# A change to a kernel

A Trainium2 kernel in raw Bass. Each change is traced through the code before it is run; then its result is given, and at the end why.

## The inputs

From the reference program:

~~~python
kernel_name = 'mk_adaln_d2_jaxref_r4_310d83'
~~~

The reference program's inputs, by name, type and shape:

~~~text
L0_attn_hidden_states: float32 [4, 512, 512]
L0_attn_Wq: float32 [512, 512]
L0_attn_Wk: float32 [512, 512]
L0_attn_Wv: float32 [512, 1024]
L0_attn_Wq_exp: float32 [8, 64, 384]
L0_attn_Wk_exp: float32 [8, 64, 384]
L0_attn_Wgate: float32 [64, 4]
L0_attn_Wg: float32 [512, 1024]
L0_attn_Wo: float32 [1024, 512]
L0_ffn_router_logits: float32 [512, 8]
L0_ffn_gating_einsum: float32 [8, 2, 512, 512]
L0_ffn_linear: float32 [8, 512, 512]
L0_ffn_per_expert_scale: float32 [8]
L0_ffn_router_scale: float32 [512]
L0_c: float32 [4, 512]
L0_wmod: float32 [512, 3072]
L1_attn_Wq: float32 [512, 256]
L1_attn_Wk: float32 [512, 256]
L1_attn_Wv: float32 [512, 512]
L1_attn_Wg: float32 [512, 512]
L1_attn_Wgk1: float32 [512, 16]
L1_attn_Wgk2: float32 [16, 256]
L1_attn_bgk2: float32 [256]
L1_attn_norm_w: float32 [32]
L1_attn_Wo: float32 [512, 512]
L1_ffn_wq_gate: int32 [1408, 512]
L1_ffn_s_gate: float32 [1408]
L1_ffn_wq_up: int32 [1408, 512]
L1_ffn_s_up: float32 [1408]
L1_ffn_wq_down: int32 [512, 1408]
L1_ffn_s_down: float32 [512]
L1_c: float32 [4, 512]
L1_wmod: float32 [512, 3072]
~~~

## The kernel

This version passes the check below. Parts that the changes do not touch are left out, as marked.

~~~python
from contextlib import ExitStack
import numpy as np
import concourse.bass as bass
import concourse.mybir as mybir
from concourse.alu_op_type import AluOpType as ALU
F32 = mybir.dt.float32
BF16 = mybir.dt.bfloat16
I32 = mybir.dt.int32
F32R = mybir.dt.float32r
ACT = mybir.ActivationFunctionType
AX = mybir.AxisListType
P = 128
B, T, D = 4, 512, 512
TT = T // P
DC = D // P
EPS = 1e-5
H, DH, R, SH = 8, 64, 6, 2
# ... lines 18 to 21 left out
U = B * H
# ... lines 23 to 31 left out
HG = 2
GPH = GH // HG
HID = 1408
HC = HID // P
# ... lines 36 to 57 left out
def identity(nc, eng, ident, sem, start=0):
    eng.memset(ident[:, :], 0.0).then_inc(sem, 1)
    eng.wait_ge(sem, start + 1)
    eng.affine_select(out=ident[:, :], in_=ident[:, :], compare_op=ALU.not_equal, fill=1.0, base=0,
# ... lines 62 to 64 left out
def attention_inputs(nc, a, s, x):
    with ExitStack() as ctx:
        m = Scope(nc, ctx, "proj", s["sems"])
        two = range(2)
        hT = (s["hT"], s["hT_lo"])
# ... lines 70 to 72 left out
        NW = NQ
        raw = [m.sb(f"raw{p}", [P, DC, P]) for p in two]
        W = [[m.sb(f"W_{part}{p}", [P, DC, P], F32R) for part in ("hi", "lo")] for p in range(NW)]
# ... lines 76 to 86 left out
        Wv = [[m.sb(f"Wv_{part}{n}", [P, DC, 512], F32R) for part in ("hi", "lo")] for n in range(NV)]
        Wgate = m.sb("Wgate", [P, 2 * NR])
        RING = 4
# ... lines 90 to 104 left out
        bank = [m.ps(f"bank{i}") for i in range(RING)]
# ... lines 106 to 136 left out
        NT = len(tiles)
# ... lines 138 to 238 left out
        def _(pool):
# ... lines 240 to 245 left out
            nc.gpsimd.affine_select(out=below[:, :, :], in_=below[:, :, :], compare_op=ALU.is_ge, fill=1.0, base=0,
                                    pattern=[[-1, NR], [1, NR]], channel_multiplier=0).then_inc(below_in, 1)
            def low(n, hi, lo, whole, hi_sem, lo_sem):
                pool.wait_ge(hi_sem, n + 1)
                nc.gpsimd.tensor_tensor(lo[:, :, :], whole[:, :, :], hi[:, :, :].bitcast(F32), ALU.subtract).then_inc(lo_sem, 1)
            for c in range(NC):
                low(c, *W[c % NW], raw[c % 2], hi_ready, lo_ready)
# ... lines 253 to 256 left out
                if c in (NC - 3, NC - 2):
                    n = c - (NC - 3)
                    low(n, *Wv[n], raw_v[n], v_hi, v_lo)
# ... lines 260 to 266 left out
        def _(pe):
# ... lines 268 to 312 left out
            for i, (what, c, b) in enumerate(tiles):
# ... lines 314 to 321 left out
                passes = [(k, x, y) for k in range(DC) for x, y in ((0, 0), (1, 0), (0, 1))]
                for n, (k, x, y) in enumerate(passes):
                    if what == "v":
                        seq, t = divmod(b, TT)
                        lhsT, rhs = hT[x][:, seq, k, t * P:(t + 1) * P], Wv[c][y][:, k, :]
                    else:
                        lhsT, rhs = W[c % NW][x][:, k, :], hT[y][:, b, k, :]
                    last = nc.tensor.matmul(bank[i % RING][:, :], lhsT, rhs, start=(n == 0), stop=(n == len(passes) - 1))
# ... lines 330 to 361 left out
        def _(act):
            def high(c):
# ... lines 364 to 366 left out
                nc.scalar.copy(W[c % NW][0][:, :, :], raw[c % 2][:, :, :]).then_inc(hi_ready, 1)
# ... lines 368 to 370 left out
            def shifted(b):
                for c in range(DC):
# ... lines 373 to 378 left out
                    nc.scalar.copy(hT[0][:, b, c, :], whole[:, c, :]).then_inc(hT_hi, 1)
# ... lines 380 to 395 left out
            for i, (what, c, b) in enumerate(tiles[:FEATURE_TILES]):
# ... lines 397 to 406 left out
                if i == EXP_AT * B:
                    act.wait_ge(zero_ready, 2)
                    for dst, n in ((WqB, "Wq_exp"), (WkB, "Wk_exp")):
                        for j, pair in enumerate(PAIRS):
                            for half, r in enumerate(pair):
                                part = slice(half * DH, (half + 1) * DH)
                                to = part if n == "Wq_exp" else slice(PLACE[j][half] * DH, (PLACE[j][half] + 1) * DH)
                                act.dma_start(dst[part, :, j, to], a[f"L0_attn_{n}"][:, r].rearrange("h e d -> e h d")
# ... lines 415 to 420 left out
                nc.scalar.activation(tile[i % RING][:, :], bank[i % RING][:, :], ACT.Silu if what == "g" else ACT.Copy
# ... lines 422 to 443 left out
        def _(dve):
# ... lines 445 to 450 left out
            def take(i):
                dve.wait_ge(mm_done, i + 1)
                tile_free(dve, i)
                V.tensor_copy(tile[i % RING][:, :], bank[i % RING][:, :]).then_inc(dve_evac, 1)
# ... lines 455 to 481 left out
            def low(b):
                for c in range(DC):
                    dve.wait_ge(hT_hi, DC * b + c + 1)
                    V.tensor_tensor(hT[1][:, b, c, :], whole[:, c, :], hT[0][:, b, c, :].bitcast(F32), ALU.subtract
                                    ).then_inc(hT_low, 1)
# ... lines 487 to 508 left out
            for b in range(B):
                if b + 1 < B:
                    measured(b + 1)
                low(b)
# ... lines 513 to 582 left out
def attention(nc, a, s):
    with ExitStack() as ctx:
        m = Scope(nc, ctx, "attn", s["sems"])
        two = range(2)
# ... lines 587 to 632 left out
        fill = s["rows_x"].rearrange("(u p t) d -> u p t d", u=U, p=P)
# ... lines 634 to 652 left out
        def _(sp):
# ... lines 654 to 680 left out
            def step(i, p, u, first):
# ... lines 682 to 692 left out
                sp.dma_start(at(fill, u).rearrange("o p t d -> p (o t) d"),
# ... lines 694 to 795 left out
        def _(pe):
# ... lines 797 to 837 left out
            def values(i, p, u, first, part):
                if part == 0:
# ... lines 840 to 843 left out
                for c in (2 * part, 2 * part + 1):
                    last = nc.tensor.matmul(ps_o[:, :], v[p][:, c, :], mixedT[p][:, c, :], start=(c == 0), stop=(c == TT - 1))
                if part == 1:
# ... lines 847 to 878 left out
            for part in two:
                values(*before(U // 2, 0, U), False, part)
# ... lines 881 to 1011 left out
def project_out(nc, a, s, oT, Wo, x, out, layer, kind, stage, h=None, parts=False):
    with ExitStack() as ctx:
        m = Scope(nc, ctx, stage, s["sems"])
        two = range(2)
        KC, NT = Wo.shape[0] // P, B * TT
        RAWS, BANKS = 4, 4 if h is None else 3
        late = s["late"] if h is not None else None
        raw_w = [late[0][:, i, :] if h is not None else m.sb(f"raw_w{i}", [P, D])[:, :] for i in range(RAWS)]
        W = [m.sb(f"W_{part}", [P, KC, D], F32R) for part in ("hi", "lo")]
        o_raw = [late[3][:, 2 * i:2 * i + 2, :].rearrange("p a (c q) -> p (a c) q", q=P) if h is not None and i < 2
                 else m.sb(f"o_raw{i}", [P, KC, P])[:, :, :] for i in range(3)]
        o = [[m.sb(f"o_{part}{p}", [P, KC, P], F32R) for part in ("hi", "lo")] for p in two]
# ... lines 1024 to 1032 left out
        if h is None:
            hT = s["hT"]
        else:
            hT = m.sb("hT", [P, 2, DC, T])
# ... lines 1037 to 1058 left out
        bank = [m.ps(f"bank{i}") for i in range(BANKS)]
# ... lines 1060 to 1071 left out
        logit_bank = lambda b: ps_logit if b < B - 1 else bank[(NT + 2) % BANKS]
# ... lines 1073 to 1118 left out
        def _(pool):
# ... lines 1120 to 1127 left out
            def route_constants():
# ... lines 1129 to 1140 left out
                nc.gpsimd.affine_select(out=earlier[:, :], in_=earlier[:, :], compare_op=ALU.is_ge, fill=0.0, base=-1,
                                        pattern=[[1, P]], channel_multiplier=-1).then_inc(route_const, 1)
                nc.gpsimd.affine_select(out=below[:, :, :, :], in_=below[:, :, :, :], compare_op=ALU.is_ge, fill=1.0, base=0,
# ... lines 1144 to 1148 left out
            def low(n):
                pool.wait_ge(ohi_ready, n + 1)
                nc.gpsimd.tensor_tensor(o[n % 2][1][:, :, :], o_raw[n % 3], o[n % 2][0][:, :, :].bitcast(F32),
                                        ALU.subtract).then_inc(olo_ready, 1)
# ... lines 1153 to 1158 left out
            low(0)
            identity(nc, nc.gpsimd, ident, const_ready)
            nc.gpsimd.memset(eps[:, :], EPS).then_inc(const_ready, 1)
            low(1)
            features_in()
            for n in range(NT):
                if 1 <= n < NT - 1:
                    low(n + 1)
# ... lines 1167 to 1180 left out
        def _(pe):
# ... lines 1182 to 1190 left out
            def logits(b):
# ... lines 1192 to 1198 left out
                for t in range(TT):
                    for c in range(DC):
                        last = nc.tensor.matmul(logit_bank(b)[:, t * E:(t + 1) * E], hT[:, kept(b), c, t * P:(t + 1) * P], Wr[:, c, :],
                                                start=(c == 0), stop=(c == DC - 1))
                last.then_inc(logit_done, 1)
            def modulation(k):
                pe.wait_ge(mod_w_in[k], 16)
                pe.wait_ge(gated, NT - 2 + k)
                for c in range(DC):
                    last = nc.tensor.matmul(bank[(NT + k) % BANKS][0:B, :], s["sT"][:, 1, c, :], s["mod_x"][:, k, c, :],
# ... lines 1209 to 1221 left out
            for n in range(NT):
# ... lines 1223 to 1225 left out
                for c in range(KC):
                    if n == 0:
                        pe.wait_ge(wlo_ready, c + 1)
                    for k, (i, j) in enumerate(((0, 0), (1, 0), (0, 1))):
                        last = nc.tensor.matmul(bank[n % BANKS][:, :], o[n % 2][i][:, c, :], W[j][:, c, :], start=(c + k == 0),
# ... lines 1231 to 1248 left out
        def _(act):
# ... lines 1250 to 1257 left out
            def take(b):
# ... lines 1259 to 1262 left out
                for c in range(DC):
# ... lines 1264 to 1266 left out
                    nc.scalar.activation(whole[c][:, :] if parts else hT[:, kept(b), c, :], ps_tr[c][:, :], ACT.Identity,
                                         scale=modT[:, 1, c, b:b + 1], bias=modT[:, 0, c, b:b + 1]).then_inc(hT_ready, 1)
                if parts:
                    for c in range(DC):
                        act.wait_ge(hT_ready, DC * b + c + 1)
                        nc.scalar.copy(hT[:, b, c, :], whole[c][:, :]).then_inc(hi_ready, 1)
# ... lines 1273 to 1276 left out
            def modulation(k):
                act.wait_ge(mod_done, k + 1)
                nc.scalar.activation(mod_row[k], bank[(NT + k) % BANKS][0:B, :], ACT.Copy, bias=float(k)).then_inc(mod_taken, 1)
# ... lines 1280 to 1292 left out
            for j in range(KC):
                if j >= RAWS:
                    act.wait_ge(w_in[j % RAWS], 16 * (j // RAWS))
                nc.scalar.copy(W[0][:, j, :], raw_w[j % RAWS]).then_inc(whi_ready, 1)
# ... lines 1297 to 1324 left out
        def _(dve):
# ... lines 1326 to 1355 left out
            def low(b):
                for c in range(DC):
                    dve.wait_ge(hi_ready, DC * b + c + 1)
                    V.tensor_tensor(s["hT_lo"][:, b, c, :], whole[c][:, :], hT[:, b, c, :].bitcast(F32), ALU.subtract
                                    ).then_inc(lo_ready, 1)
            def after(b):
                if h is not None:
                    shift(b)
                if parts:
                    low(b)
# ... lines 1366 to 1396 left out
            for j in range(KC):
                dve.wait_ge(whi_ready, j + 1)
                V.tensor_tensor(W[1][:, j, :], raw_w[j % RAWS], W[0][:, j, :].bitcast(F32), ALU.subtract
                                ).then_inc(wlo_ready, 1)
            for n in range(NT):
# ... lines 1402 to 1411 left out
                V.tensor_tensor(y[n % 2][:, :], bank[n % BANKS][:, :], g[p][:, :], ALU.mult).then_inc(gated, 1)
# ... lines 1413 to 1440 left out
def expert_mixture(nc, a, s, taken):
    with ExitStack() as ctx:
        m = Scope(nc, ctx, "moe", s["sems"])
        two = range(2)
        NT = B * TT
# ... lines 1446 to 1451 left out
        weights = lambda z, p: [[z.sb(f"{n}_{part}{p}", [P, DC, w], F32R) for part in ("hi", "lo")]
                                for n, w in (("Wgu", 2 * HF), ("Wd", D))]
        W1 = weights(m, 1)
        xT = [[m.sb(f"xT_{part}{i}", [P, DC, P], F32R) for part in ("hi", "lo")] for i in range(XRING)]
        y = [m.sb(f"y{p}", [P, BT, D]) for p in two]
        W = (weights(m, 0), W1)
# ... lines 1458 to 1460 left out
        ms, std, r0, r1, tot = (m.sb(n, [P, NT]) for n in ("ms", "std", "r0", "r1", "tot"))
# ... lines 1462 to 1477 left out
        actT = [[m.sb(f"actT_{part}{p}", [P, HTC, P], F32R) for part in ("hi", "lo")] for p in two]
# ... lines 1479 to 1496 left out
        def half(n, k):
            return W[n % 2][0 if k < OF_UP else 1], slice(k, k + 1) if k < OF_UP else slice(2 * (k - OF_UP), 2 * (k - OF_UP) + 2)
# ... lines 1499 to 1554 left out
        def _(pe):
# ... lines 1556 to 1562 left out
            passes = ((0, 0), (1, 0), (0, 1))
# ... lines 1564 to 1578 left out
            def product(out, lhs, rhs, at, done):
                for c in range(DC):
                    for i, j in passes:
# ... lines 1582 to 1584 left out
            def gate(u):
# ... lines 1586 to 1593 left out
                product(ps_gate[u % 2], xT[u % XRING], W[n % 2][0], slice(0, HF), gate_done)
            def up(u):
# ... lines 1596 to 1598 left out
                product(ps_up[u % 2], xT[u % XRING], W[n % 2][0], slice(HF, 2 * HF), up_done)
            def down(u):
# ... lines 1601 to 1605 left out
                product(ps_out[u % 2], actT[u % 2], W[n % 2][1], slice(0, D), out_done)
# ... lines 1607 to 1620 left out
        def _(act):
            act.wait_ge(std_in, 1)
            nc.scalar.activation(std[:, :], ms[:, :], ACT.Sqrt).then_inc(std_done, 1)
# ... lines 1624 to 1686 left out
        def _(dve):
# ... lines 1688 to 1691 left out
            V.tensor_scalar(ms[:, :], s["ssq"][:, :], 1.0 / D, 1e-6, ALU.mult, ALU.add).then_inc(std_in, 1)
# ... lines 1693 to 1695 left out
            ch.link(V.scalar_tensor_tensor(out=r1[:, :], in0=r1[:, :], scalar=-0.5, in1=ms[:, :], op0=ALU.mult, op1=ALU.mult))
# ... lines 1697 to 1753 left out
            def weigh(u):
                dve.wait_ge(gel_ready, u + 1)
                dve.wait_ge(up_done, u + 1)
                if u >= 2:
                    dve.wait_ge(a_turned, u - 1)
                V.tensor_tensor(act_[u % 2][:, :], ps_up[u % 2][:, :], gel[u % 2][:, :], ALU.mult).then_inc(act_ready, 1)
            for k in range(CHUNKS):
                low_weights(0, k)
            for u in range(AHEAD):
                low_rows(u)
            for u in range(NU):
                n, t = divmod(u, BT)
                after = [k for k in range(CHUNKS) if n + 1 < NBLK and k // (CHUNKS // BT) == t]
                if u:
                    low_act(u - 1)
                for k in after[:2]:
                    low_weights(n + 1, k)
                weigh(u)
                if u + AHEAD < NU:
                    low_rows(u + AHEAD)
                for k in after[2:]:
                    low_weights(n + 1, k)
            low_act(NU - 1)
GLA_TILES = ([("gk", 0), ("z", 0), ("z", 1)] + [("v", j) for j in range(4)] + [("q", j) for j in range(HG)]
             + [("k", j) for j in range(HG)] + [("g", j) for j in range(4)])
# ... lines 1779 to 1791 stand in the diff
        return nc.scalar.copy(s["glow"][0:LR, :], src[0:LR, :])
    if what == "z":
        return nc.scalar.activation(z[:, j, :], src[:, :], ACT.Identity, bias=s["gbias"][:, j:j + 1])
    if what == "v":
        return nc.scalar.copy(v[:, :], src[:, :])
    if what == "q":
        return nc.scalar.activation(q[:, j, :], src[:, :], ACT.Copy, scale=DK ** -0.5)
    if what == "k":
        return nc.scalar.copy(k[:, j, :], src[:, :])
    return nc.scalar.activation(gsg[:, j // 2, j % 2, :], src[:, :], ACT.Silu)
def mixture_and_inputs(nc, a, s, x, out):
    with ExitStack() as ctx:
        m = Scope(nc, ctx, "head", s["sems"])
        two = range(2)
        NT, HALVES, PER, RAWS = B * TT, 2 * B, TT // 2, 3
        row_i, weight, W = s["row_i"], s["weight"], s["gW"]
        first = [m.sb(f"hT_{part}", [P, DC, T], F32R) for part in ("hi", "lo")]
        hT = lambda y, b: first[y][:, :, :] if b == 0 else s["ghT"][y][:, b - 1, :, :]
        ident, modT, eps = m.sb("ident", [P, P]), s["modT1"], m.sb("eps", [P, 1])
        raw = [m.sb(f"raw{p}", [P, DC, P]) for p in range(RAWS)]
        y1, y2 = ([s["gvb"][:, k + PER * p:k + PER * (p + 1), :] for p in two] for k in (0, 2 * PER))
        xs = [m.sb(f"xs{p}", [P, PER, D]) for p in range(4)]
# ... lines 1814 to 1822 left out
        bank = [m.ps(f"bank{p}") for p in two]
# ... lines 1824 to 1830 left out
        gathered = [[m.sem(f"gathered{p}_{t}") for t in range(PER)] for p in two]
# ... lines 1832 to 1835 left out
        tok = lambda z: z.rearrange("b (h t p) d -> (b h) p t d", p=P, t=PER)
# ... lines 1837 to 1841 left out
        GROUP = 5
        @block.sync
        def _(sp):
# ... lines 1845 to 1855 left out
            def rows_first(h):
                for t in range(PER):
# ... lines 1858 to 1874 left out
            for n in range(HALVES):
# ... lines 1876 to 1878 left out
                sp.wait_ge(x_ready, PER * (n + 1))
# ... lines 1880 to 1895 left out
        def _(pool):
            for n in range(HALVES):
                if n >= 2:
                    pool.wait_ge(x_ready, PER * (n - 1))
                for t in range(PER):
                    at = n * PER + t
# ... lines 1902 to 1912 left out
        def _(pe):
# ... lines 1914 to 1925 left out
            for i, (what, j) in enumerate(GLA_TILES):
# ... lines 1927 to 1933 left out
                w = None if what == "z" else W[GLA_CHUNKS.index((what, j))]
                gla_product(nc, bank[i % 2], what, j, w, [hT(y, 0) for y in two], s).then_inc(g_done, 1)
                if i % GROUP == GROUP - 1:
                    turn(i // GROUP + 1)
        @block.scalar
        def _(act):
            def high(c):
                w = widths[c]
                act.wait_ge(raw_in[c % RAWS], 16 * (c // RAWS + 1))
                nc.scalar.copy(W[c][0][:, :, 0:w], raw[c % RAWS][:, :, 0:w]).then_inc(hi_ready, 1)
            def weigh(n):
                h, t = divmod(n, PER)
                act.wait_ge(gathered[h % 2][t], 32 * (h // 2 + 1))
                nc.scalar.activation(y1[h % 2][:, t, :], y1[h % 2][:, t, :], ACT.Copy, scale=weight[:, 0, n:n + 1]
                                     ).then_inc(weighed, 1)
# ... lines 1949 to 1951 left out
            def normalised(b):
                act.wait_ge(rstd_ready, b + 1)
                for t in range(TT):
# ... lines 1955 to 1957 left out
                    nc.scalar.activation(hn[n % 2][:, :], xs[n // PER % 4][:, t % PER, :], ACT.Identity,
                                         scale=rstd[b % 2][:, t:t + 1], bias=nmr[b % 2][:, t:t + 1]).then_inc(hn_ready, 1)
            def shifted(b):
                act.wait_ge(tr_done, TT * (b + 1))
                for c in range(DC):
# ... lines 1963 to 1968 left out
                    nc.scalar.copy(hT(0, b)[:, c, :], whole[c % 2][:, :]).then_inc(hT_hi, 1)
            def evacuate(i):
                what, j = GLA_TILES[i]
                act.wait_ge(g_done, i + 1)
                if what == "v" and j >= 2:
                    act.wait_ge(v_stored[j % 2], 16 * (j // 2))
                if (what, j) == ("g", 0):
                    act.wait_ge(ls_ready, 1)
                gla_evacuation(nc, bank[i % 2], what, j, s, z, gsg, s["gq"][0], s["gk"][0], v[j % 2]).then_inc(g_evac, 1)
                if what == "v":
                    act.wait_ge(g_evac, i + 1)
                    act.dma_start(s["gv"][0, j * P:(j + 1) * P, :], v[j % 2][:, :]).then_inc(v_stored[j % 2], 16)
            def log_sigmoid():
                act.wait_ge(g_evac, GLA_AT["z", 1] + 1)
                nc.scalar.activation(na, z[:, :, :], ACT.Abs).then_inc(abs_ready, 1)
                act.wait_ge(abs_ready, 1)
                nc.scalar.activation(na, na, ACT.Exp, scale=-1.0).then_inc(ex_ready, 1)
                act.wait_ge(ex_ready, 1)
                nc.scalar.activation(na, na, ACT.Ln, bias=s["gone"][:, :]).then_inc(ln_ready, 1)
            def decay():
                act.wait_ge(ls_ready, 1)
                nc.scalar.activation(z[:, :, :], z[:, :, :], ACT.Exp, scale=1.0 / 16).then_inc(dec_ready, 1)
            high(0)
            for n in range(TT):
                weigh(n)
            high(1)
            high(2)
            later = iter(range(3, NC))
            act.wait_ge(zero_ready, 2)
# ... lines 1998 to 2018 stand in the diff
                if b == 2:
                    decay()
# ... lines 2021 to 2026 stand in the diff
                    evacuate(i)
            for p in two:
                act.wait_ge(v_stored[p], 32)
        @block.vector
        def _(dve):
            V = nc.vector
            ch = Chain(dve, stats)
            def low_weights(c):
                w = widths[c]
                dve.wait_ge(hi_ready, c + 1)
                V.tensor_tensor(W[c][1][:, :, 0:w], raw[c % RAWS][:, :, 0:w], W[c][0][:, :, 0:w].bitcast(F32), ALU.subtract
                                ).then_inc(lo_ready, 1)
            def mix(n):
                h, t = divmod(n, PER)
                b = n // TT
                one, two_, to = y1[h % 2][:, t, :], y2[h % 2][:, t, :], xs[h % 4][:, t, :]
                dve.wait_ge(weighed, n + 1)
                V.scalar_tensor_tensor(out=one, in0=two_, scalar=weight[:, 1, n:n + 1], in1=one, op0=ALU.mult, op1=ALU.add
                                       ).then_inc(mixed, 1)
                if n % TT == 0:
                    dve.wait_ge(g_in[b % 2], 16 * (b // 2 + 1))
# ... lines 2048 to 2059 left out
                last.then_inc(var_ready, 1)
                dve.wait_ge(var_ready, b + 1)
                dve.wait_ge(std_ready, b + 1)
                ch.step(V.tensor_scalar(half_var[:, :], mv[p][:, :, 1], EPS, -0.5, ALU.add, ALU.mult))
                ch.link(V.reciprocal(r0[:, :], std[p][:, :]))
                ch.link(V.tensor_tensor(r1[:, :], r0[:, :], r0[:, :], ALU.mult))
                ch.link(V.tensor_tensor(r1[:, :], r1[:, :], half_var[:, :], ALU.mult))
                ch.link(V.scalar_tensor_tensor(out=rstd[p][:, :], in0=r1[:, :], scalar=1.5, in1=r0[:, :], op0=ALU.add,
                                               op1=ALU.mult))
                V.scalar_tensor_tensor(out=nmr[p][:, :], in0=mv[p][:, :, 0], scalar=-1.0, in1=rstd[p][:, :], op0=ALU.mult,
                                       op1=ALU.mult).then_inc(rstd_ready, 1)
            def low(b):
                for c in range(DC):
                    dve.wait_ge(hT_hi, DC * b + c + 1)
                    V.tensor_tensor(hT(1, b)[:, c, :], whole[c % 2][:, :], hT(0, b)[:, c, :].bitcast(F32), ALU.subtract
                                    ).then_inc(hT_low, 1)
            def log_sigmoid():
                dve.wait_ge(ln_ready, 1)
                V.scalar_tensor_tensor(out=z[:, :, :], in0=z[:, :, :], scalar=0.0, in1=na, op0=ALU.min, op1=ALU.subtract
                                       ).then_inc(ls_ready, 1)
            low_weights(0)
# ... lines 2081 to 2089 stand in the diff
                            break
                scales(b)
# ... lines 2092 to 2099 stand in the diff
        m = Scope(nc, ctx, "scan", s["sems"])
        two = range(2)
        NV, RING, AHEAD = GV, 4, 8
        PAIRS, WEIGHED_PAIRS = 3, RING // 2
# ... lines 2104 to 2110 stand in the diff
        gq, gk, gdec = ([s[n][0], half_sets[n]] for n in ("gq", "gk", "gdec"))
        gsg = [s["gsg"][0], gsg_odd]
        sel = m.sb("sel", [P, 2 * P - GPH])
        mean = m.sb("mean", [P, P])
        eps = m.sb("eps", [P, 1])
        nw = m.sb("nw", [P, 2])
        kv, st = ([m.sb(f"{n}{i}", [P, 2 * T]) for i in range(PAIRS)] for n in ("kv", "st"))
        qs = [m.sb(f"qs{i}", [P, 2, T]) for i in range(WEIGHED_PAIRS)]
        vb, v_in = s["gvb"], s["v_in"]
        osb, osq = (m.sb(n, [P, 2, T]) for n in ("osb", "osq"))
        norm = s["gnorm"]
        v = [m.sb(f"v{p}", [P, T]) for p in two]
        lnms = osq[:, 0, :]
        ps_dec, bank = [m.ps(f"ps_dec{i}", (P, 2 * T)) for i in two], [m.ps(f"ps_bank{i}") for i in two]
        ps_q, ps_o, rstd = m.ps("ps_q"), m.ps("ps_o"), osq[:, 1, :]
        const_ready, nw_in, dec_copied, q_copied, kv_ready, st_ready, qs_ready, summed, o_ready, sq_ready, ln_ready = (
            m.sem(n) for n in ("const_ready", "nw_in", "dec_copied", "q_copied", "kv_ready", "st_ready", "qs_ready", "summed",
                               "o_ready", "sq_ready", "ln_ready"))
        rstd_ready, norm_ready, gated, stored, pool_qs_ready = (m.sem(n) for n in (
            "rstd_ready", "norm_ready", "gated", "stored", "pool_qs_ready"))
        bank_done, bank_taken, abs_ready, ex_ready, lg_ready, ls_ready, dec_ready = (m.sem(n) for n in (
            "bank_done", "bank_taken", "abs_ready", "ex_ready", "lg_ready", "ls_ready", "dec_ready"))
        v_stored = [m.sem(f"v_stored{p}") for p in two]
        dec_reset = m.sem("dec_reset")
        s["wo_raw"] = [s["gsg"][0][:, i // 2, i % 2, :] for i in range(DC)]
        s["go_raw"] = [z.rearrange("p (c q) -> p c q", q=P) for z in (s["gq"][0][:, 0, :], s["gq"][0][:, 1, :], s["gk"][0][:, 0, :])]
        s["wo_in"], s["go_in"], s["go_stored"] = [m.sem(f"wo_in{i}") for i in range(DC)], [m.sem(f"go_in{i}") for i in range(3)], stored
        block = ctx.enter_context(nc.Block())
        by_pool = lambda i: i >= NV and i % RING == RING - 1
        items = []
        at_step = {}
# ... lines 2142 to 2148 stand in the diff
            if n and j == SQUARES_AT:
                put(i, ("ms", n - 1, 0))
            if b + 1 < B and e % 4 == 1 and e // 4 < NGT:
                put(i, GLA_TILES[e // 4] + (b + 1,))
        put(NB * NV, ("ms", NB - 1, 0))
        number = {item: r for r, item in enumerate(items)}
        def weighed(eng, i):
            if by_pool(i):
                eng.wait_ge(pool_qs_ready, (i - NV) // RING + 1)
            else:
                eng.wait_ge(qs_ready, i // 2 + 1)
        def projected(eng, what, j, b):
            if b:
                eng.wait_ge(bank_taken, number[what, j, b] + 1)
        gv = s["gv"].rearrange("b (g v h) t -> (b g) v h t", g=HG, h=GPH)
        go = s["goT"].rearrange("b (g w p) t -> (b g) p w t", g=HG, p=P)
        @block.sync
        def _(sp):
            for i in range(AHEAD, NB * NV):
                n, j = divmod(i, NV)
                sp.wait_ge(kv_ready, (i - AHEAD) // 2 + 1)
                if i == 2 * AHEAD:
                    for w in two:
                        src = a["L1_attn_norm_w"][w * HALF:(w + 1) * HALF].rearrange("(v o) -> v o", o=1)
                        sp.dma_start(nw[:, w:w + 1], src.unsqueeze(1).to_broadcast([HALF, GPH, 1])).then_inc(nw_in, 16)
# ... lines 2174 to 2188 left out
        def _(pool):
            G = nc.gpsimd
            ch = Chain(pool, const_ready)
            def constants():
# ... lines 2193 to 2197 left out
                ch.link(G.affine_select(out=mid, in_=mid, compare_op=ALU.is_ge, fill=0.0, base=0, pattern=[[-DK, GPH]],
                                        channel_multiplier=1))
                ch.link(G.affine_select(out=mid, in_=mid, compare_op=ALU.is_ge, fill=0.0, base=DK - 1, pattern=[[DK, GPH]],
                                        channel_multiplier=-1))
            def one_diagonal(d):
                ch.link(G.affine_select(out=mean[:, :], in_=mean[:, :], compare_op=ALU.not_equal, fill=1.0 / GV,
# ... lines 2204 to 2217 left out
            for m_ in range(NB * NV // 2):
# ... lines 2219 to 2237 left out
                if n and j == FINISH_AT + 2:
# ... lines 2239 to 2242 left out
        def _(dve):
# ... lines 2244 to 2253 left out
            def weigh(m_):
                i = 2 * m_
                k = 1 if by_pool(i + 1) else 2
                dve.wait_ge(st_ready, m_ + 1)
                dve.wait_ge(q_copied, i // NV + 1)
                if i >= RING:
                    dve.wait_ge(summed, i - RING + k)
                V.tensor_tensor(qs[m_ % WEIGHED_PAIRS][:, :k, :], st[m_ % PAIRS][:, :k * T].rearrange("p (y t) -> p y t", t=T),
                                ps_q[:, :].unsqueeze(1).to_broadcast([P, k, T]), ALU.mult).then_inc(qs_ready, 1)
            def log_sigmoid(b):
                z, na = gdec[b % 2], gsg[b % 2][:, :, 0, :]
                dve.wait_ge(lg_ready, b)
                V.scalar_tensor_tensor(out=z[:, :, :], in0=z[:, :, :], scalar=0.0, in1=na, op0=ALU.min, op1=ALU.subtract
                                       ).then_inc(ls_ready, 1)
            for n in two:
                V.memset(ps_dec[n][:, T:T + 1], 0.0).then_inc(dec_reset, 1)
            dve.wait_ge(dec_reset, 2)
            for m_ in range(NB * NV // 2):
                i = 2 * m_
                n, j = divmod(i, NV)
                b, e = divmod(i, PER_B)
                if j == 0:
                    dve.wait_ge(dec_copied, 2 * (n + 1))
                dve.wait_ge(kv_ready, m_ + 1)
                if m_ >= PAIRS:
                    weighed(dve, i - 2 * PAIRS)
                    weighed(dve, i - 2 * PAIRS + 1)
                V.tensor_tensor_scan(st[m_ % PAIRS][:, :], ps_dec[n % 2][:, :], kv[m_ % PAIRS][:, :], 0.0, ALU.mult, ALU.add).then_inc(st_ready, 1)
                if m_:
                    weigh(m_ - 1)
                if n and j == FINISH_AT:
                    finish(n - 1)
                if b + 1 < B and e == LESS_AT:
                    log_sigmoid(b + 1)
            weigh(NB * NV // 2 - 1)
            finish(NB - 1)
# ... lines 2290 to 2298 stand in the diff
                    if n == 0:
                        pe.wait_ge(const_ready, 6 + 2 * P // GPH - 1)
                    pe.wait_ge(sq_ready, n * 2 + 2)
                    for w in two:
# ... lines 2303 to 2312 stand in the diff
                weighed(pe, i)
                if d == 0 and i:
# ... lines 2315 to 2324 stand in the diff
                b, h = divmod(n, HG)
                if n >= 2:
                    act.wait_ge(st_ready, (n - 1) * NV // 2)
                if b:
                    act.wait_ge(dec_ready, b)
                nc.scalar.copy(ps_dec[n % 2][:, :T], gdec[b % 2][:, h, :]).then_inc(dec_copied, 1)
                nc.scalar.copy(ps_dec[n % 2][:, T + 1:], gdec[b % 2][:, h, 1:]).then_inc(dec_copied, 1)
            def copy_q(n):
                b, h = divmod(n, HG)
                projected(act, "q", h, b)
                if n:
                    weighed(act, n * NV - 1 - (1 if by_pool(n * NV - 1) else 0))
                nc.scalar.copy(ps_q[:, :], gq[b % 2][:, h, :]).then_inc(q_copied, 1)
            def take(n, w):
                act.wait_ge(summed, n * NV + (w + 1) * HALF)
                if n and w == 0:
                    act.wait_ge(norm_ready, n * 2)
                nc.scalar.copy(osb[:, w, :], ps_o[:, :]).then_inc(o_ready, 1)
                act.wait_ge(o_ready, n * 2 + w + 1)
                nc.scalar.activation(osq[:, w, :], osb[:, w, :], ACT.Square).then_inc(sq_ready, 1)
            def root(n, r):
                if n == 0:
                    act.wait_ge(const_ready, 3)
                act.wait_ge(bank_done, r + 1)
                nc.scalar.activation(lnms, bank[r % 2][:, :], ACT.Ln, bias=eps[:, :]).then_inc(bank_taken, 1)
# ... lines 2350 to 2354 left out
            def evacuate(r):
                what, j, b = items[r]
                act.wait_ge(bank_done, r + 1)
                if what in "qk":
                    act.wait_ge(kv_ready, (b - 1) * PER_B // 2)
                    if b >= 2:
                        act.wait_ge(pool_qs_ready, ((b - 1) * PER_B - NV) // RING)
                if what == "v":
                    m_ = 4 * (b - 1) + j
                    if m_ >= 2:
                        act.wait_ge(v_stored[j % 2], 16 * (m_ // 2))
                if (what, j) == ("g", 0):
                    act.wait_ge(ls_ready, b)
                gla_evacuation(nc, bank[r % 2], what, j, s, gdec[b % 2], gsg[b % 2], gq[b % 2], gk[b % 2], v[j % 2]
                               ).then_inc(bank_taken, 1)
                if what == "v":
                    act.wait_ge(bank_taken, r + 1)
                    act.dma_start(s["gv"][b, j * P:(j + 1) * P, :], v[j % 2][:, :]).then_inc(v_stored[j % 2], 16)
            def logs(b):
                z, na = gdec[b % 2], gsg[b % 2][:, :, 0, :]
                act.wait_ge(bank_taken, number["z", 1, b] + 1)
                if b >= 2:
                    act.wait_ge(gated, (b - 1) * HG * 2)
                nc.scalar.activation(na, z[:, :, :], ACT.Abs).then_inc(abs_ready, 1)
                act.wait_ge(abs_ready, b)
                nc.scalar.activation(na, na, ACT.Exp, scale=-1.0).then_inc(ex_ready, 1)
                act.wait_ge(ex_ready, b)
                nc.scalar.activation(na, na, ACT.Ln, bias=s["gone"][:, :]).then_inc(lg_ready, 1)
            def decay(b):
                z = gdec[b % 2]
                act.wait_ge(ls_ready, b)
                nc.scalar.activation(z[:, :, :], z[:, :, :], ACT.Exp, scale=1.0 / 16).then_inc(dec_ready, 1)
            act.wait_ge(dec_reset, 2)
            copy_decay(0)
            for i in range(NB * NV):
                n, j = divmod(i, NV)
                b, e = divmod(i, PER_B)
                if j == 0:
# ... lines 2393 to 2401 stand in the diff
                for r in at_step.get(i - TILE_LATE, ()):
                    if items[r][0] != "ms":
                        evacuate(r)
                for r in at_step.get(i - SQUARES_LATE, ()):
                    if items[r][0] == "ms":
                        root(items[r][1], r)
                if b + 1 < B and e == LOG_AT:
                    logs(b + 1)
                if b + 1 < B and e == DECAY_AT:
                    decay(b + 1)
            take(NB - 1, 1)
            for r in at_step[NB * NV]:
                root(items[r][1], r)
            store(NB - 1)
def project_and_up(nc, a, s, x, out):
    with ExitStack() as ctx:
        m = Scope(nc, ctx, "up", s["sems"])
        two = range(2)
        Wo, oT = a["L1_attn_Wo"], s["goT"]
        NT, KIND = B * TT, 2
        hT = (s["hT"], s["hT_lo"])
        gsg, gq, gk, gdec = (s[n][0] for n in ("gsg", "gq", "gk", "gdec"))
        raw_w, w_in, o_raw, o_in = s["wo_raw"], s["wo_in"], s["go_raw"], s["go_in"]
        W_out = [z[:, B - 1, :, :] for z in hT]
# ... lines 2426 to 2433 left out
        W = [[m.sb(f"W_{part}", [P, 2, DC, P], F32R) for part in ("hi", "lo")], s["W_odd"]]
        SPLIT, AHEAD = 4, 10
        down_raw = [z[:, p, :].bitcast(I32) for z in (gq, gk, gdec) for p in two]
        down_w = [s["gnorm"][:, p, :] for p in two]
        down_first = [[o[p][i][:, :, :].rearrange("p c q -> p (c q)") for p in two]
                      + [W[1][i][:, q, :, :].rearrange("p c n -> p (c n)") for q in two] for i in two]
# ... lines 2440 to 2451 left out
        bank, ps_tr, ps_gate, ps_up = ([m.ps(f"ps_{n}{i}") for i in two] for n in ("out", "tr", "gate", "up"))
# ... lines 2453 to 2512 left out
        def _(pool):
            def low(n):
                pool.wait_ge(ohi_ready, n + 1)
                nc.gpsimd.tensor_tensor(o[n % 2][1][:, :, :], o_raw[n % 3], o[n % 2][0][:, :, :].bitcast(F32),
                                        ALU.subtract).then_inc(olo_ready, 1)
            def low_up(i, p, j):
                pool.wait_ge(uhi_ready, j + 1)
                nc.gpsimd.tensor_tensor(W[p][1][:, :, :, :], w, W[p][0][:, :, :, :].bitcast(F32), ALU.subtract
                                        ).then_inc(ulo_ready, 1)
            low(0)
            identity(nc, nc.gpsimd, ident, const_ready)
            nc.gpsimd.memset(eps[:, :], EPS).then_inc(const_ready, 1)
            for n in range(NT):
                if n + 1 < NT:
                    low(n + 1)
# ... lines 2528 to 2540 left out
        def _(pe):
# ... lines 2542 to 2550 left out
            def product(p, b, into):
                for g_, dst in enumerate((ps_gate[into], ps_up[into])):
                    passes = [(W[p][x_][:, g_, c, :], hT[y_][:, b, c, :]) for c in range(DC) for x_, y_ in ((0, 0), (1, 0), (0, 1))]
                    for k, (lhsT, rhs) in enumerate(passes):
                        last = nc.tensor.matmul(dst[:, :], lhsT, rhs, start=(k == 0), stop=(k == len(passes) - 1))
# ... lines 2556 to 2569 left out
            for n in range(NT):
# ... lines 2571 to 2573 left out
                for c in range(DC):
                    if n == 0:
                        pe.wait_ge(wlo_ready, c + 1)
                    for k, (i, j) in enumerate(((0, 0), (1, 0), (0, 1))):
                        last = nc.tensor.matmul(bank[n % 2][:, :], o[n % 2][i][:, c, :], W_out[j][:, c, :], start=(c + k == 0),
# ... lines 2579 to 2591 left out
        def _(act):
# ... lines 2593 to 2603 left out
            def take(b, half):
# ... lines 2605 to 2614 left out
                for c in range(2 * half, 2 * half + 2):
                    act.wait_ge(hT_ready, DC * b + c + 1)
                    nc.scalar.copy(hT[0][:, b, c, :], whole[c]).then_inc(hi_ready, 1)
            def high_up(p, j, freed):
# ... lines 2619 to 2621 left out
                nc.scalar.copy(W[p][0][:, :, :, :], w).then_inc(uhi_ready, 1)
# ... lines 2623 to 2674 left out
        def _(dve):
# ... lines 2676 to 2698 left out
            def low(b, half):
                for c in range(2 * half, 2 * half + 2):
                    dve.wait_ge(hi_ready, DC * b + c + 1)
                    V.tensor_tensor(hT[1][:, b, c, :], whole[c], hT[0][:, b, c, :].bitcast(F32), ALU.subtract
                                    ).then_inc(lo_ready, 1)
# ... lines 2704 to 2736 left out
            for n in range(NT):
# ... lines 2738 to 2744 left out
                V.tensor_tensor(y[n % 2], bank[n % 2][:, :], g[p], ALU.mult).then_inc(gated, 1)
# ... lines 2746 to 2753 left out
                if b and t >= 2:
                    low(b - 1, t - 2)
# ... lines 2756 to 2764 left out
            low(B - 1, 0)
            first(4)
            low(B - 1, 1)
# ... lines 2768 to 2774 left out
def ffn_down(nc, a, s, x, out):
    with ExitStack() as ctx:
        m = Scope(nc, ctx, "down", s["sems"])
        two, three = range(2), range(3)
        NT = B * TT
        raw, raw_in, w, SPLIT, AHEAD = s["down_raw"], s["down_in"], s["down_w"], s["SPLIT"], s["AHEAD"]
        flat = [s[n][:, :, :, :].rearrange("p b c t -> p (b c t)") for n in ("hT", "hT_lo")]
        W = [first + [z[:, j * D:(j + 1) * D] for j in range(SPLIT, HC)] for first, z in zip(s["down_first"], flat)]
        place = (slice(0, HC * P), slice(HC * D, HC * D + HC * P))
        actT = [[z[:, at].rearrange("p (j q) -> p j q", q=P) for z in flat] for at in place]
        actT.append([m.sb(f"act_{part}", [P, HC, P], F32R)[:, :, :] for part in ("hi", "lo")])
        xs, y = ([z[:, p, :] for p in two] for z in (s["gq"][0], s["gk"][0]))
        sd, g = m.sb("sd", [P, D]), s["gsg"][0][:, :, :, :].rearrange("p h w t -> p (h w) t")
        bank = [m.ps(f"bank{i}") for i in three]
# ... lines 2789 to 2817 left out
        def _(pool):
            for j in range(SPLIT, HC):
                pool.wait_ge(whi_ready, j - SPLIT + 1)
                nc.gpsimd.tensor_tensor(W[1][j], w[j % 2], W[0][j].bitcast(F32), ALU.subtract).then_inc(wlo_ready, 1)
        @block.tensor
        def _(pe):
            def chunk(n, j):
                for k, (x_, y_) in enumerate(((0, 0), (1, 0), (0, 1))):
                    last = nc.tensor.matmul(bank[n % 3][:, :], actT[n % 3][x_][:, j, :], W[y_][j], start=(j + k == 0),
# ... lines 2827 to 2844 left out
        def _(sc):
# ... lines 2846 to 2851 left out
            for j in range(SPLIT, HC):
                sc.wait_ge(w_ready, j - SPLIT + 1)
                nc.scalar.copy(W[0][j], w[j % 2]).then_inc(whi_ready, 1)
# ... lines 2855 to 2857 left out
        def _(dve):
            V = nc.vector
            def low(n):
                dve.wait_ge(hi_ready, n + 1)
                V.tensor_tensor(actT[n % 3][1], act(n), actT[n % 3][0].bitcast(F32), ALU.subtract).then_inc(lo_ready, 1)
# ... lines 2863 to 2869 left out
            low(0)
            low(1)
            for j in range(SPLIT + 2, HC):
                prepare(j)
            low(2)
# ... lines 2875 to 2878 left out
            for n in range(NT):
                p = n % 2
                if 3 <= n + 2 < NT:
                    low(n + 2)
# ... lines 2883 to 2885 left out
                V.tensor_tensor(y[p], bank[n % 3][:, :], g[:, n // TT, :], ALU.mult).then_inc(gated, 1)
# ... lines 2887 to 2894 left out
def build(nc, a, out):
# ... lines 2896 to 2908 left out
    def keep(ctx, name, shape, dt=F32):
        uses[name] = uses.get(name, 0) + 1
        s[name] = ctx.enter_context(nc.sbuf_tensor(f"{name}_{uses[name]}", shape, dt))
    with ExitStack() as early:
# ... lines 2913 to 2920 left out
        with ExitStack() as mid:
            for k in (0, 3):
                keep(mid, f"late{k}", [P, TT, D])
            with ExitStack() as ctx:
                keep(ctx, "coef", [P, U, TT, 8])
                with ExitStack() as inner:
                    for n in ("hT", "hT_lo"):
# ... lines 2928 to 2944 left out
        with ExitStack() as held:
# ... lines 2946 to 2950 left out
            with ExitStack() as ctx:
                m = Scope(nc, ctx, "gla", s["sems"])
                s["gW"] = [[m.sb(f"W{c}_{part}", [P, DC, LR if what == "gk" else P], F32R) for part in ("hi", "lo")]
                           for c, (what, _) in enumerate(GLA_CHUNKS)]
                s["ghT"] = [m.sb(f"hT_{part}", [P, B - 1, DC, T], F32R) for part in ("hi", "lo")]
                s["gWgk2"], s["glow"] = m.sb("Wgk2", [P, GH * DK]), m.sb("low", [P, T])
# ... lines 2957 to 2960 left out
            for n in ("hT", "hT_lo"):
# ... lines 2962 to 2964 left out
            s["o_parts"] = [[m.sb(f"o_{part}{p}", [P, DC, P], F32R) for part in ("hi", "lo")] for p in range(2)]
            s["W_odd"] = [m.sb(f"W_{part}", [P, 2, DC, P], F32R) for part in ("hi", "lo")]
            project_and_up(nc, a, s, x2, x3)
            ffn_down(nc, a, s, x3, out)
def laid_out(inputs):
    x = {n: np.asarray(v) for n, v in inputs.items()}
# ... lines 2971 to 2981 left out
    return {n: np.ascontiguousarray(v) for n, v in x.items()}
def kernel(**inputs):
# ... lines 2984 to 2987 left out
    for name, x in laid_out(inputs).items():
# ... lines 2989 to 2994 left out
~~~

## The check

Each version is built for the chip and then run in the instruction-level simulator with its race detector on. The run must end, and the outputs must be finite and agree with the reference within bounds. A version can fail by a data race, a semaphore race, a deadlock, NaN or inf, wrong values, a read of memory that it has not written, or a refusal by the build. The simulator fills memory that was never written with NaN and refuses most reads of bytes that still belong to an earlier tile. The race detector takes semaphore waits and drains, with what follows from them, as order. Queue order serves between TensorE's matmuls and transposes, except in the row-tile case below; on another engine it does not order a compute instruction's write after an earlier compute instruction's read, whatever the distance. It also counts as data races, when nothing orders them, two engines on one PSUM bank and 32-partition quadrant, reads included; two matmuls from different row tiles of one tiling mode into one bank and quadrant; and two Pool instructions in which different Q7 cores both read or both write the same 16 partitions, the cores being counted from each operand's start partition. A wait on an engine's compute instruction covers its earlier compute instructions. Most reads of SBUF or PSUM bytes last written under another tensor's name are refused, padding included.

## Change 1, to the kernel above

~~~diff
--- before.py
+++ after.py
@@ -1779,13 +1779,14 @@
 GLA_CHUNKS = [t for t in GLA_TILES if t[0] != "z"]
 GLA_AT = {t: i for i, t in enumerate(GLA_TILES)}
 NGT = len(GLA_TILES)
-def gla_product(nc, out, what, j, W, hT, s):
+def gla_product(nc, out, what, j, W, hT, s, part=None):
     if what == "z":
         return nc.tensor.matmul(out[:, :], s["gWgk2"][:, j * P:(j + 1) * P], s["glow"][:, :], start=True, stop=True)
     w = LR if what == "gk" else P
     passes = [(k, x, y) for k in range(DC) for x, y in ((0, 0), (1, 0), (0, 1))]
     for n, (k, x, y) in enumerate(passes):
-        last = nc.tensor.matmul(out[0:w, :], W[x][:, k, 0:w], hT[y][:, k, :], start=(n == 0), stop=(n == len(passes) - 1))
+        if part in (None, k):
+            last = nc.tensor.matmul(out[0:w, :], W[x][:, k, 0:w], hT[y][:, k, :], start=(n == 0), stop=(n == len(passes) - 1))
     return last
 def gla_evacuation(nc, src, what, j, s, z, gsg, q, k, v):
     if what == "gk":
@@ -1998,21 +1999,17 @@
             act.wait_ge(const_ready, 4)
             for b in range(B):
                 for t in range(TT if b else 0):
+                    if b == 1 and t < TT - 1:
+                        evacuate(t)
                     for c in later:
                         high(c)
                         break
                     if b * TT + t + PER < NT:
                         weigh(b * TT + t + PER)
-                    if t:
-                        i = GROUP * (b - 1) + t - 1
-                        evacuate(i)
-                        if GLA_TILES[i] == ("z", 1):
-                            log_sigmoid()
+                    if b > 1 and t:
+                        evacuate(GROUP * (b - 1) + t - 1)
                 deviation(b)
                 normalised(b)
-                if b == 0:
-                    for n in range(TT, TT + PER):
-                        weigh(n)
                 late = range(GROUP * b - 2, GROUP * b) if b else ()
                 for i in late if b < B - 1 else ():
                     evacuate(i)
@@ -2021,6 +2018,11 @@
                 if b == 0:
                     act.wait_ge(c_in, 32)
                 shifted(b)
+                if b == 0:
+                    for n in range(TT, TT + PER):
+                        weigh(n)
+                if b == 1:
+                    log_sigmoid()
                 for c in (next(later), next(later)) if b == 0 else ():
                     high(c)
                 for i in late if b == B - 1 else ():
@@ -2081,9 +2083,13 @@
             later = iter(range(3, NC))
             for b in range(B):
                 for t in range(TT):
+                    if b == 1 and t == 0:
+                        low(0)
                     mix(b * TT + t)
-                    if b and t == 1:
+                    if b > 1 and t == 1:
                         low(b - 1)
+                        if b == 2:
+                            log_sigmoid()
                     for _ in range(2 if b and t >= 1 else 0):
                         for c in later:
                             low_weights(c)
@@ -2092,8 +2098,6 @@
                 if b == 0:
                     low_weights(1)
                     low_weights(2)
-                if b == 1:
-                    log_sigmoid()
             low(B - 1)
 def linear_attention(nc, a, s):
     with ExitStack() as ctx:
@@ -2104,7 +2108,7 @@
         NB = B * HG
         HALF = NV // 2
         PER_B = HG * NV
-        FINISH_AT, TILE_LATE, SQUARES_LATE = 10, 3, 2
+        FINISH_AT, TILE_LATE, SQUARES_LATE = 10, DC - 1, 1
         W = s["gW"]
         half_sets = {n: m.sb(f"{n}1", [P, HG, T]) for n in ("gq", "gk", "gdec")}
         gsg_odd = m.sb("gsg1", [P, HG, 2, T])
@@ -2142,7 +2146,7 @@
         def put(step, item):
             at_step.setdefault(step, []).append(len(items))
             items.append(item)
-        LOG_AT, LESS_AT, DECAY_AT, SQUARES_AT = 18, 28, 34, 3
+        LOG_AT, LESS_AT, DECAY_AT, SQUARES_AT = 18, 28, 34, 4
         for i in range(NB * NV):
             n, j = divmod(i, NV)
             b, e = divmod(i, PER_B)
@@ -2290,9 +2294,9 @@
         @block.tensor
         def _(pe):
             pe.wait_ge(const_ready, 6)
-            def fill(r):
+            def fill(r, part):
                 what, j, b = items[r]
-                if r >= 2:
+                if r >= 2 and part == 0:
                     pe.wait_ge(bank_taken, r - 1)
                 if what == "ms":
                     n = j
@@ -2303,10 +2307,14 @@
                         last = nc.tensor.matmul(bank[r % 2][:, :], mean[:, :], osq[:, w, :], start=(w == 0), stop=(w == 1))
                     last.then_inc(bank_done, 1)
                     return
+                if what == "z" and part < DC - 1:
+                    return
                 if (what, j) == ("z", 0):
                     pe.wait_ge(bank_taken, number["gk", 0, b] + 1)
                 w = None if what == "z" else W[GLA_CHUNKS.index((what, j))]
-                gla_product(nc, bank[r % 2], what, j, w, [s["ghT"][y][:, b - 1, :, :] for y in two], s).then_inc(bank_done, 1)
+                last = gla_product(nc, bank[r % 2], what, j, w, [s["ghT"][y][:, b - 1, :, :] for y in two], s, part)
+                if part == DC - 1:
+                    last.then_inc(bank_done, 1)
             for i in range(NB * NV):
                 n, j = divmod(i, NV)
                 w, d = divmod(j, HALF)
@@ -2315,10 +2323,15 @@
                     pe.wait_ge(o_ready, n * 2 + w)
                 nc.tensor.matmul(ps_o[:, :], sel[:, P - GPH - GPH * d:2 * P - GPH - GPH * d], qs[i // 2 % WEIGHED_PAIRS][:, i % 2, :],
                                  start=(d == 0), stop=(d == HALF - 1)).then_inc(summed, 1)
+                for part in range(DC):
+                    for r in at_step.get(i - part, ()):
+                        if items[r][0] != "ms":
+                            fill(r, part)
                 for r in at_step.get(i, ()):
-                    fill(r)
+                    if items[r][0] == "ms":
+                        fill(r, 0)
             for r in at_step[NB * NV]:
-                fill(r)
+                fill(r, 0)
         @block.scalar
         def _(act):
             def copy_decay(n):
@@ -2393,9 +2406,9 @@
                     copy_q(n)
                 if j == NV - 6 and n + 1 < NB:
                     copy_decay(n + 1)
-                if j == 1 and n:
+                if j == 0 and n:
                     take(n - 1, 1)
-                if j == HALF + 1:
+                if j == HALF:
                     take(n, 0)
                 if n and j == FINISH_AT + 5:
                     store(n - 1)
~~~

### Trace

1. The diff, in order.
- `gla_product` gains `part=None`. With a part given it issues only the three passes of one `k` into `out[0:w, :]`.
- Head, scalar: `evacuate(0..2)` moves to the start of each `t` for b=1. The b=0 weighs 4 and 5 move after `shifted(0)`. `log_sigmoid()` moves after `shifted(1)`.
- Head, vector: `low(0)` moves before `mix(4)`, and `log_sigmoid()` moves to b=2, t=1 after `low(1)`.
- Scan: TILE_LATE stays 3 (`DC - 1`), SQUARES_LATE goes 2→1, SQUARES_AT 3→4.
- Scan, tensor: `fill(r, part)` spreads a tile over four steps in `bank[r % 2]`, touching `bank_taken` and `bank_done`.
- Scan, scalar: `take(n-1,1)` goes from j=1 to j=0, and `take(n,0)` from HALF+1 to HALF.

2. Does a split group still form one correct accumulation? Passes n=0..2 have k=0 and n=9..11 have k=3. `start=(n == 0)` fires only in part 0, and `stop` only in part 3. Between parts the PE writes `ps_o`, a separate tile. By the Trainium skill's PSUM page, a clear covers the 2 KiB bank of its own output, so the open group in `bank[r % 2]` keeps its bits. The head calls without `part`; `part in (None, k)` is then always true. `last` is bound for parts 0..3.

3. Can two tile groups overlap? Tiles are put at e=1,5,9,...,57 (15 tiles), so parts run at 1-4, 5-8, ..., 57-60. No two tiles overlap. "ms" stands at j=4. In one batch that is e=4 and, with NV=32 as the constants suggest, e=36, the step of part 3 of the tile put at e=1 or e=33. The part loop precedes the ms loop, so `bank_done` rises for tile r, then for ms r+1. The numbering from `put` agrees: the tile at 33 is r, ms at 36 is r+1, the tile at 37 is r+2. The `bank_done, r + 1` waits therefore match their products.

4. Bank reuse. Part 0 of r+2 at step 37 waits `bank_taken` ≥ r+1, so tile r is evacuated. ACT does that at step 36 and needs only PE step 36. ms r+1 waits for item r-1 (the tile at 29), evacuated at ACT step 32. The tile at 41 (r+3) needs ms r+1 taken, and its root is at ACT step 36+1=37. ACT's order is r at 36, r+1 at 37, r+2 at 40, so the counts stay in item order. Parts 1..3 lack a wait, but they are later matmuls into the bank that part 0 acquired.

5. "z" tiles: part 0 waits `bank_taken`, then returns; part 3 issues the one matmul. z0 (put at 5) runs at step 8 and waits for gk's evacuation, done at ACT step 4. z1 runs at step 12 and is evacuated at ACT step 12. `logs` at 18 waits for it. The wait of the returned part is kept because it comes before the return.

6. The last ms: `at_step[NB * NV]` holds it alone; `fill(r, 0)` waits `sq_ready` 2·NB, given by `take(NB - 1, 1)`, which ACT runs before the root. In the last batch no tile is put, so no part is cut off by the loop end.

7. Does `take` one step earlier close a cycle? ACT step n·NV: `copy_q(n)` first, then `take(n-1,1)` waiting `summed` ≥ n·NV, which is PE step n·NV-1. That step needs the last weighing of group n-1. DVE does its share after scan m_=n·NV/2, which needs `dec_copied` 2(n+1), given at j=NV-6 earlier. DVE's next `weigh` needs `q_copied` n+1, issued before the take. PE step n·NV waits `o_ready` 2n, given by this take, and the evacuation of the tile put at 29 (ACT e=32) follows the take. No edge runs backwards. The Pool lines for its weighing are left out; its kv work needs earlier evacuations only as far as printed lines show.

8. `take(n,0)` at j=16 waits `summed` n·NV+16, PE step 15, and `norm_ready` 2n. The root runs at j=5 and DVE's finish at 10, so the chain is ahead. `osq` reuse: `root` writes `lnms` only after `bank_done`, so the ms matmuls have read `osq`. Square rewrites `osq` only after `norm_ready`, which follows the rstd users.

9. Head, ACT order. b=1: evacuate(0), high(5), weigh(6); evacuate(1), high(6), weigh(7); evacuate(2), high(7), weigh(8); high(8), weigh(9); then late 3,4. b=2: 5,6,7 then 8,9. b=3: 10,11,12 then 13,14. All 15 occur once, in order, so `g_evac` counts match. Tile 4 needs bank 0 from tile 2, evacuated before `normalised(1)`, so the PE can reach `turn(1)`, which the hn ring needs.

10. `low(0)` against `shifted(0)`: `whole[c % 2]` alternates, so the two engines must advance together. DVE before it holds scales(0) and low_weights(1),(2), which need high(1),(2), issued earlier. It then runs `low(0)` before `mix(4)`, and ACT runs `shifted(0)` before weigh(4),(5). The two orders agree. Had `low(0)` stayed after mix(5), the moved weighs would have locked. PE tile 0 gets hT_low and lo_ready from these without any b=1 mix.

11. `high(6)` needs raw slot 0 freed by low_weights(3), at DVE b=1 t=1 after mix(5). weigh(5) and high(3),(4) are issued by then. high(8) needs low_weights(5), after mix(6), which needs weigh(6), issued at t=0. The ring moves.

12. `shifted(0)` now waits `c_in` 32 before weighs 4 and 5. Could that load sit on the sync queue behind `x_ready` 6? Its issue is in lines left out, so nothing printed shows that cycle.

13. log_sigmoid: ACT waits `g_evac` 3 and gives `ln_ready` after `shifted(1)`. DVE takes it after mix(9) and low(1), and weigh(8),(9) are issued at b=1. `decay()` at b=2 waits `ls_ready`, and DVE reaches it with no need of decay. `evacuate(11)`, ("g",0), also waits `ls_ready`, which guards `na`. mix(10) needs weigh(10) at ACT b=2 t=0, before decay.

14. Weighing: no race, mismatch or cycle follows from the printed lines. The riskiest access is part 0 of a tile overwriting a scan bank around ms; `if r >= 2 and part == 0: pe.wait_ge(bank_taken, r - 1)` closes it. The riskiest order is the `low(0)`/`shifted(0)` pairing, closed by its place before `mix(4)`. The residual risk is the unseen issue of `c_in` and Pool's loop. The version is expected to pass.

Verdict before the run: it passes the check (chance of passing: 83 in 100).

### Result

The version passed the check. It also gave the right result on a Trainium2 chip.

## Why change 1 passed

A near version deadlocked:

~~~text
DeadlockException: Deadlock detected!
simulate(): machine quiescent with 43 timeline(s) still parked — deadlock:
  core 0 I-14397: parked on SemWait { wait: SyncWait { sync_type: semaphore, id: 155, ant_name: Some("scan_kv_ready"), wait_mode: sem_ge_imm, wait_value: Some(16), wait_reg: None }, receive_overhead_ns: 0 }
  core 0 I-15036: parked on SemWait { wait: SyncWait { sync_type: semaphore, id: 156, ant_name: Some("scan_st_ready"), wait_mode: sem_ge_imm, wait_value: Some(13), wait_reg: None }, receive_overhead_ns: 35 }
[cut]
~~~

From that version to this one:

~~~diff
--- before.py
+++ after.py
@@ -2407,7 +2407,7 @@
                 if j == NV - 6 and n + 1 < NB:
                     copy_decay(n + 1)
-                if j == 1 and n:
+                if j == 0 and n:
                     take(n - 1, 1)
-                if j == HALF + 1:
+                if j == HALF:
                     take(n, 0)
                 if n and j == FINISH_AT + 5:
~~~

The easiest place to break is the moved `take`. PE step i waits at `d == 0` for `o_ready, n * 2 + w` before its `summed` matmul and only then issues tile parts. A tile put at e=13 gets part 3 at step 16, and the one put at e=29 gets it at step 32. ACT evacuates them at those same steps, since `TILE_LATE` is `DC - 1` = 3.

With HALF = 16 (inferred: `HALF = NV // 2` and `NV` is `GV`, whose value is left out), the near version reaches ACT step 16, where `evacuate` waits `bank_done` 4. PE step 16 waits `o_ready` 1, which only `take(0, 0)` at ACT step 17 would raise. That is a cycle.

The message fits. With `summed` held at 16, DVE's `weigh(10)` needs 18 and follows scan 11, so `st_ready` rests at 12. The waits printed are `scan_st_ready` 13 and `scan_kv_ready` 16. The link to kv pair 15 reusing the slot of pair 12 is likely, as Pool's lines are left out and the printed part of the message, which is cut, shows none of the `o_ready`, `bank_done` or `summed` waits.

`if j == HALF:` and `if j == 0 and n:` put each `take` ahead of that step's `evacuate`, and of the PE it needs only the previous step. The rule comes from the code: waits on an in-order queue must not form a cycle.

The trace in hindsight. Step 7 decided it: "the evacuation of the tile put at 29 (ACT e=32) follows the take" is the edge that breaks the cycle at step 32. Step 8 checked `take(n,0)` at j=16 only for `summed`, `norm_ready` and `osq`. It did not name the twin tile put at 13, where the near version stops first. Step 14 then ranked the bank reuse and the `low(0)` order as riskiest, not the moved `take`. Step 12 (`c_in`), Pool's part in step 7, the `finish` timing in step 8 and the rings in steps 9 and 10 rested partly on left-out lines. The pass settles that none of them locks in this program.

To carry over. When a product is split over loop steps so that its last part lands on a step whose matmul waits for another engine, check that this engine signals before it waits for that product, at every group boundary and not just the first one found.
